# A change to a kernel

A Trainium2 kernel in raw Bass. Each change is traced through the code before it is run; then its result is given, and at the end why.

## The inputs

The reference program's inputs, by name, type and shape:

~~~text
L0_attn_a_x: float32 [16, 256, 128]
L0_attn_a_A_log: float32 [4, 64]
L0_attn_a_Dp: float32 [4, 128]
L0_attn_a_W_in: float32 [4, 512, 128]
L0_attn_a_b_in: float32 [4, 512]
L0_attn_a_W_xp: float32 [4, 64, 256]
L0_attn_a_b_xp: float32 [4, 64]
L0_attn_a_W_dt: float32 [4, 128, 256]
L0_attn_a_b_dt: float32 [4, 128]
L0_attn_a_W_out: float32 [4, 128, 256]
L0_attn_a_b_out: float32 [4, 128]
L0_attn_a_W_qkv: float32 [4, 384, 128]
L0_attn_a_b_qkv: float32 [4, 384]
L0_attn_a_W_ao: float32 [4, 128, 128]
L0_attn_a_b_ao: float32 [4, 128]
L0_attn_a_g1: float32 [4, 128]
L0_attn_a_be1: float32 [4, 128]
L0_attn_a_g2: float32 [4, 128]
L0_attn_a_be2: float32 [4, 128]
L0_attn_a_W_f1: float32 [4, 512, 128]
L0_attn_a_b_f1: float32 [4, 512]
L0_attn_a_W_f2: float32 [4, 128, 512]
L0_attn_a_b_f2: float32 [4, 128]
L0_attn_b_Wq: float32 [128, 128]
L0_attn_b_bq: float32 [128]
L0_attn_b_Wk: float32 [128, 128]
L0_attn_b_bk: float32 [128]
L0_attn_b_Wv: float32 [128, 128]
L0_attn_b_bv: float32 [128]
L0_attn_b_Wo: float32 [128, 128]
L0_attn_b_bo: float32 [128]
L0_attn_b_sample_idx: int32 [35]
L0_ffn_router_w: float32 [128, 16]
L0_ffn_expert_bias: float32 [16]
L0_ffn_shared_w1: float32 [1, 128, 512]
L0_ffn_shared_w2: float32 [1, 128, 512]
L0_ffn_shared_w3: float32 [1, 512, 128]
L0_ffn_routed_w1: float32 [16, 128, 128]
L0_ffn_routed_w2: float32 [16, 128, 128]
L0_ffn_routed_w3: float32 [16, 128, 128]
~~~

## The kernel

This version passes the check below. Parts that the changes do not touch are left out, as marked.

~~~python
from contextlib import ExitStack
import concourse.bass as bass
from concourse import mybir
F32 = mybir.dt.float32
F32R = mybir.dt.float32r
I32 = mybir.dt.int32
ALU = mybir.AluOpType
ACT = mybir.ActivationFunctionType
AX = mybir.AxisListType
ds = bass.ds
P = 128
BATCH, SEQ, D = 16, 256, 128
TOK = BATCH * SEQ
CH = 512
NC = TOK // CH
LAYERS, STATES, HEADS, DH = 4, 64, 16, 8
# ... lines 17 to 23 left out
QSCALE = 1.0 / DH ** 0.5
# ... lines 25 to 30 left out
GROUPS = 4
# ... lines 32 to 51 left out
def build_program(nc, x_d, mw_d, xp_d, tw_d, w12_d, gw_d, idx_d, out_d):
    ctx = ExitStack()
    with ctx:
# ... lines 55 to 67 left out
        xa = streams[:, 0:TOK]
# ... lines 69 to 89 left out
        def T(name, k=0, n=None):
            a, m = TW[name]
            return tw[:, a + k:a + k + (m if n is None else n)]
# ... lines 93 to 164 left out
        before = at("before", [P, ntile], where=w)
# ... lines 166 to 207 left out
        headrep = at("headrep", [P, ROWS // HEADS, HEADS], where=w)
        headrow = at("headrow", [ROWS, D], where=w)
        step16 = at("step16", [ROWS, ROWS // HEADS - 1], where=w)
# ... lines 211 to 225 left out
        hqk32 = at("hqk32", [P, 2, SEQ], where=w)
# ... lines 227 to 230 left out
        hmx = at("hmx", [P, 4, 2, HEADS], where=w)
        hrow = at("hrow", [P, 2, 2, SEQ], where=w)
        hhl = at("hhl", [P, 2, 2, HEADS], F32R, where=w)
# ... lines 234 to 245 left out
        headmask = at("headmask", [P, HEADS], where=w)
        kbd = at("kbd", [P, 2, HEADS, SC], where=w)
        qf = at("qf", [P, 2, SEQ], where=w)
        mxq = at("mxq", [P, 2, 2, HEADS], where=w)
        mall = at("mall", [P, 2, BATCH, HEADS], where=w)
        mrow = at("mrow", [P, 2, SEQ], where=w)
        mwork = at("mwork", [P, 2, SEQ], where=w)
        mtop = at("mtop", [P, 2, 8], where=w)
        mgt = at("mgt", [P, 2, SEQ], where=w)
        meq = at("meq", [P, 2, SEQ], where=w)
# ... lines 256 to 262 stand in the diff
        counted = {}
        def counter(name, n=1):
            s = sem(name)
            counted[s.name] = (s, n)
# ... lines 267 to 350 left out
        hd_qk = counter("hd_qk")
        hd_q = counter("hd_q", 2)
# ... lines 353 to 355 left out
        hd_scat = counter("hd_scat", 64)
        hd_am = counter("hd_am", 16)
        hd_max = [counter(f"hd_max{k}", 8 - 4 * k) for k in range(2)]
        hd_red = counter("hd_red", 4)
# ... lines 360 to 377 left out
        hd_bo = counter("hd_bo")
# ... lines 379 to 409 left out
        def nth(s, c, k=0):
            n = counted[s.name][1]
            return n * c + (n * CREDIT + k + 1)
        def every(s, c):
            n = counted[s.name][1]
            return n * c + n * (CREDIT + 1)
# ... lines 416 to 458 left out
        pe_steps = {0: 1, 1: 5, "samples": 3, "rows": 4}
# ... lines 460 to 462 left out
        def _(sp):
            for c in range(NC):
                sp.dma_start(res[:, c * CH:(c + 1) * CH], x_d[:, c * CH:(c + 1) * CH]).then_inc(chunk_in[c], 16)
            for s, n in counted.values():
                sp.sem_inc(s, CREDIT * n)
            def load_layer(l):
                sp.dma_start(mw[:, 0:MSPLIT], mw_d[ds(l, 1), :, 0:MSPLIT].rearrange("o p n -> (o p) n"))\
                  .then_inc(load_m, 16)
                for hb in range(2):
                    sp.dma_start(wxp[:, hb, :, hb * STATES:(hb + 1) * STATES],
                                 xp_d[ds(l, 1)].rearrange("o p k n -> (o p) k n")).then_inc(load_m, 16)
            def load_network(l):
                sp.dma_start(mw[:, MSPLIT:MCOLS], mw_d[ds(l, 1), :, MSPLIT:MCOLS].rearrange("o p n -> (o p) n"))\
                  .then_inc(load_f, 16)
            def load_attention(l):
                sp.dma_start(tw[:], tw_d[ds(l, 1)].rearrange("o p n -> (o p) n")).then_inc(load_t, 16)
            sp.dma_start(w12raw[:], w12_d).then_inc(load_g, 16)
            sp.wait_ge(setup_done, 1)
            load_layer(0)
            load_attention(0)
# ... lines 483 to 499 stand in the diff
                def send_max(b, r):
                    B = l * BATCH + b
                    sp.wait_ge(hd_mt, nth(hd_mt, B))
                    for part in range(2):
                        sp.dma_start(hqk[r][24 + part:P:32, :, 0].bitcast(F32),
# ... lines 505 to 517 stand in the diff
            with sp.Fori(0, LAYERS) as l:
                sp.wait_ge(m3_res, every(m3_res, l * NC + (NC - 1)))
                sp.sem_inc(waited, 1)
                load_layer(l + 1)
                sp.wait_ge(pool_step, cleared(l))
                sp.sem_inc(waited, 1)
                head_attention(l)
                sp.wait_ge(hd_ao, every(hd_ao, l * BATCH + (BATCH - 1)))
                sp.sem_inc(waited, 1)
                load_attention(l + 1)
                sp.wait_ge(f_out, every(f_out, l * NC + (NC - 1)))
                sp.sem_inc(waited, 1)
                load_network(l + 1)
            def experts(n):
# ... lines 532 to 535 left out
                for q in range(BATCHES // 2):
                    sp.wait_ge(slots_in[q % 2], every(slots_in[q % 2], n * (BATCHES // 4) + q // 2 - 1))
# ... lines 538 to 554 left out
            for b in range(BATCH):
                if b >= 2:
                    sp.wait_ge(rows_in[b % 2], 16 * (b // 2))
                sp.dma_start(srr[:, b, :], rank_d[b * HEADS:(b + 1) * HEADS, :].unsqueeze(0)
                             .broadcast_to([ROWS // HEADS, HEADS, SEQ])).then_inc(rows_in[b % 2], 16)
# ... lines 560 to 567 left out
        def _(pe):
            mm = nc.tensor.matmul
            def norm(n, src, ready=None, hooks=None):
                def quad(q):
                    def centered(k):
                        c = q * 4 + k
                        if ready:
                            ready(c)
                        pe.wait_ge(ln_unit, nth(ln_unit, n * NC + c - 4))
                        mm(ps[:, k, :], center[:], src[:, ds(c * CH, CH)], start=True, stop=True).then_inc(ln_cen, 1)
                    def variance(k):
                        C = n * NC + q * 4 + k
                        pe.wait_ge(ln_sq, nth(ln_sq, C))
                        pe.wait_ge(ln_log, nth(ln_log, C - 2))
                        mm(ps[:, 4 + k % 2, :], average[:], sq[:, k % 2, :], start=True, stop=True).then_inc(ln_var, 1)
                        if hooks and (q, k) in hooks:
                            hooks[q, k]()
                    centered(0)
                    centered(1)
                    centered(2)
                    variance(0)
                    centered(3)
                    for k in range(1, 4):
                        variance(k)
                if hooks:
                    quad(0)
                    quad(1)
                else:
                    with pe.Fori(0, 2) as q:
                        quad(q)
            def m1(l):
                with pe.Fori(0, NC // 2) as i:
                    for u in range(2):
                        C = l * NC + i * 2 + u
                        if u == 0:
                            pe.wait_ge(f_out, every(f_out, l * NC - 1))
# ... lines 604 to 611 left out
            def m2(l):
                with pe.Fori(0, NC // 2) as i:
                    for u in range(2):
                        C = l * NC + i * 2 + u
                        if u == 0:
                            pe.wait_ge(m1_evac, every(m1_evac, l * NC + (NC - 1)))
# ... lines 618 to 638 left out
            def m3(l):
                with pe.Fori(0, NC // 4) as i:
                    def states(k):
# ... lines 642 to 644 left out
                        for hb in range(2):
                            last = mm(ps[:, 4 + k % 2, hb * SEQ:(hb + 1) * SEQ], halfsum[:, hb, :],
                                      st[:, ds((i * 4 + k) * SEQ, SEQ)], start=True, stop=True)
# ... lines 648 to 656 left out
                    pe.wait_ge(m2_uin, every(m2_uin, l * NC + (NC - 1)))
# ... lines 658 to 665 left out
            def f(l):
# ... lines 667 to 693 left out
                    for half in range(2):
                        up(c, half)
                        if c > 0:
                            down(c - 1, half)
# ... lines 698 to 727 stand in the diff
                              hqk[r][32 * g:32 * g + 26, j, 1, kt * P:(kt + 1) * P],
                              hqk[r][32 * g:32 * g + 26, j, 0, :], start=True, stop=True)
                def values(b, j, r):
                    B = l * BATCH + b
# ... lines 732 to 735 left out
                    for kt in range(2):
                        for g in range(GROUPS):
# ... lines 738 to 741 left out
                def maxima(b):
                    pe.wait_ge(hd_mlo, nth(hd_mlo, l * BATCH + b))
                    for qt in range(2):
                        last = nc.tensor.transpose(ps[0:32, 7, qt * P:(qt + 1) * P],
                                                   hhl[:, qt].bitcast(F32).rearrange("p x h -> p (x h)"), ident[:])
                    last.then_inc(hd_tp, 1)
# ... lines 748 to 751 left out
                def out(b):
                    pe.wait_ge(hd_on, nth(hd_on, l * BATCH + b))
                    for x in range(2):
                        last = mm(ps[:, 7, 0:SEQ], T("wo", x * D, D), hon[:, x, :], start=x == 0, stop=x == 1)
                    last.then_inc(hd_aop, 1)
                def value_bias():
                    for x in range(2):
                        last = mm(ps[:, 7, 0:1], T("wo", x * D, D), T("bv", x, 1), start=x == 0, stop=x == 1)
                    last.then_inc(hd_bp, 1)
                def step(b, r, first=False, second=False, n1=True, n2=True, n3=True):
                    B = l * BATCH + b
                    for p in range(8):
                        if p == 0:
                            pe.wait_ge(hd_mx, every(hd_mx, B))
                        if p == 4 and n2:
                            pe.wait_ge(hd_scat, every(hd_scat, B + 2))
# ... lines 768 to 770 left out
                        if both:
                            freed(b + ahead, o)
                        for t in range(2):
                            if both:
                                for u in range(2):
                                    last = row(o + u, ra, t)
                                    if t == 1:
                                        last.then_inc(hd_am, 1)
# ... lines 779 to 781 left out
                        if p == 0 and n3:
# ... lines 783 to 786 left out
                            project_qk(b + 3)
                        if p == 1 and not first:
                            values(b - 1, 3, (r + 3) % 4)
                        if p == 2 and not second:
                            if n3:
                                pe.wait_ge(hd_q, nth(hd_q, B + 3, 1))
# ... lines 793 to 797 left out
                        if p == 4 and not first:
                            if second:
                                pe.wait_ge(hd_q, nth(hd_q, B + 3, 1))
# ... lines 801 to 803 left out
                        if p == 5:
                            if n1:
                                if first:
                                    pe.wait_ge(hd_q, nth(hd_q, B + 3, 1))
                                else:
                                    pe.wait_ge(hd_ln, nth(hd_ln, B - 1))
                                maxima(b + 1)
# ... lines 811 to 818 left out
                                out(b - 1)
                def last():
                    values(15, 3, 3)
                def first_qk():
# ... lines 823 to 836 stand in the diff
                    pe.wait_ge(hd_ao, nth(hd_ao, l * BATCH + 14))
                    sums(15)
                def last_out():
# ... lines 840 to 863 stand in the diff
                    step()
            def router(n, c):
                def step():
                    pe.wait_ge(ln_unit, nth(ln_unit, n * NC + c))
                    for t in range(4 * c, 4 * c + 4):
                        last = mm(ps[:, 6, t * EXPERTS:(t + 1) * EXPERTS], xa[:, t * P:(t + 1) * P], G("router"),
# ... lines 870 to 875 left out
            def tokens(n):
                for c in range(NC):
                    bank = (0, 1, 2, 3, 7)[c % 5]
                    pe.wait_ge(e_ev, nth(e_ev, evicted(n, max(c - 5, -1))))
                    for t in range(4):
                        last = nc.tensor.transpose(ps[:, bank, t * P:(t + 1) * P],
                                                   xa[:, c * CH + t * P:c * CH + (t + 1) * P], ident[:])
# ... lines 883 to 889 left out
            def shared(n):
                pe.wait_ge(w3_set, n + 1)
                pe.wait_ge(e_ev, nth(e_ev, evicted(n, NC - 1)))
                def up(c, u, k):
# ... lines 894 to 900 left out
                    for bank, wh, wl, done in ((0, w1h, w1l, e_h), (2, w2h, w2l, e_g)):
                        o = ps[:, bank + s, :]
# ... lines 903 to 913 left out
                def pair(i, more):
# ... lines 915 to 924 left out
            def routed(n):
                def turn(g, q, k):
                    pe.wait_ge(slots_in[k // 2], every(slots_in[k // 2], n * (BATCHES // 4) + q))
# ... lines 928 to 997 left out
            def choose():
# ... lines 999 to 1003 left out
                def project(b, u):
                    pe.wait_ge(b_qf, nth(b_qf, b - 2))
                    mm(ps[:, u, 0:SEQ], T("wq"), streams[:, ds(b * SEQ, SEQ)], start=True, stop=True).then_inc(b_q, 1)
                project(0, 0)
                project(1, 1)
                with pe.Fori(0, BATCH // 2) as i:
                    for u in range(2):
# ... lines 1011 to 1013 left out
                        for qt in range(2):
                            pe.wait_ge(b_m, nth(b_m, b - 1, qt))
# ... lines 1016 to 1020 left out
                pe.wait_ge(b_m, every(b_m, BATCH - 1))
# ... lines 1022 to 1030 left out
                mm(ps[:, 4, 0:BATCH], T("wv"), xsum[:], start=True, stop=True).then_inc(sb_rank, 1)
            def sparse():
                def project_qk(b):
                    pe.wait_ge(sb_ql, nth(sb_ql, b - 1))
                    pe.wait_ge(sb_k, nth(sb_k, b - 1))
                    for qt in range(2):
                        at0 = b * SEQ + qt * P
                        mm(ps[:, 0, qt * P:(qt + 1) * P], xa[:, at0:at0 + P], T("wq"), start=True, stop=True)
                    mm(ps[:, 0, SEQ:CH], T("wk"), xa[:, b * SEQ:(b + 1) * SEQ], start=True, stop=True).then_inc(sb_qk, 1)
# ... lines 1040 to 1084 left out
                def context(b, bank=1):
# ... lines 1086 to 1090 left out
                    for t in range(TILES):
                        mm(ps[:, bank, 0:SEQ], sobh[:, t, :], soht[:, b % 2, t, :], start=t == 0, stop=False)
                        last = mm(ps[:, bank, 0:SEQ], sobl[:, t, :], soht[:, b % 2, t, :], start=False,
                                  stop=t == TILES - 1)
                    last.then_inc(sb_cx, 1)
                def out(b, bank=1, at0=0):
# ... lines 1097 to 1099 left out
                    mm(ps[:, bank, at0:at0 + SEQ], T("wo", 0, D), sctx[:], start=True, stop=True).then_inc(sb_out, 1)
                project_qk(0)
                project_v(0)
                pe.wait_ge(mask_ready, 1)
                for g in range(2):
                    for qt in range(2):
                        last = nc.tensor.transpose(ps[:, 2, (2 * g + qt) * P:(2 * g + qt + 1) * P],
                                                   mwork[:, g, qt * P:(qt + 1) * P], ident[:])
                last.then_inc(sb_rank, 1)
                for b in range(BATCH + 1):
# ... lines 1110 to 1113 left out
                    if b + 1 < BATCH:
                        project_qk(b + 1)
# ... lines 1116 to 1127 left out
            norm(0, res, ready=lambda c: pe.wait_ge(chunk_in[c], 16), hooks={"apart": None})
            gate(pe, LN0)
            gate(pe, SPLIT)
            with pe.Fori(0, LAYERS) as l:
                pe.wait_ge(load_m, l * 48 + 48)
                pe.sem_inc(waited, 1)
                m1(l)
                m2(l)
                m3(l)
# ... lines 1137 to 1143 stand in the diff
                norm(l * 2 + 2, xa, ready=lambda c: pe.wait_ge(hd_ao, nth(hd_ao, l * BATCH + c * 2 + 1)),
                     hooks={(0, 0): end[0], (0, 1): end[1]})
                pe.wait_ge(load_f, l * 16 + 16)
                pe.sem_inc(waited, 1)
                f(l)
            gate(pe, STAGE_A)
            pe.wait_ge(load_g, 32)
            norm(9, res, ready=lambda c: pe.wait_ge(add_res, nth(add_res, c)), hooks=routers(9))
# ... lines 1152 to 1155 left out
            norm(10, res)
# ... lines 1157 to 1160 left out
            norm(11, res, ready=lambda c: pe.wait_ge(hd_ao, nth(hd_ao, LAYERS * BATCH + (c * 2 + 1 if c != 1 else BATCH - 2))),
                 hooks={**routers(11), (0, 0): last[0], (0, 1): last[1]})
# ... lines 1163 to 1167 left out
        def _(act):
            A = nc.scalar.activation
            def norm(n, hooks=None):
                def quad(q):
                    def square(k):
                        C = n * NC + q * 4 + k
                        act.wait_ge(ln_cen, nth(ln_cen, C))
                        act.wait_ge(ln_var, nth(ln_var, C - 2))
                        A(sq[:, k % 2, :], ps[:, k, :], ACT.Square).then_inc(ln_sq, 1)
                    square(0)
                    square(1)
                    for k in range(4):
                        C = n * NC + q * 4 + k
                        act.wait_ge(ln_var, nth(ln_var, C))
                        act.wait_ge(ln_rstd, nth(ln_rstd, C - 2))
                        A(logv[:, k % 2, :], ps[:, 4 + k % 2, :], ACT.Ln, bias=acol[:, 3:4]).then_inc(ln_log, 1)
                        if k < 2:
                            square(k + 2)
                        act.wait_ge(ln_log, nth(ln_log, C))
                        act.wait_ge(ln_unit, nth(ln_unit, C - 2))
                        A(rstd[:, k % 2, :], logv[:, k % 2, :], ACT.Exp, scale=-0.5).then_inc(ln_rstd, 1)
                        if hooks and (q, k) in hooks:
                            hooks[q, k]()
                if hooks:
                    quad(0)
                    quad(1)
                else:
                    with act.Fori(0, 2) as q:
                        quad(q)
            def m1(l):
                act.preload_act_table(ACT.Silu)
                with act.Fori(0, NC // 2) as i:
                    for u in range(2):
                        C = l * NC + i * 2 + u
                        for o in range(4):
# ... lines 1203 to 1205 left out
                            dst = xi[:, o, ds((i * 2 + u) * CH, CH)] if o < 2 else sres[:, u, o - 2, :]
                            A(dst, ps[:, 4 * u + o, :], ACT.Silu, bias=M("b_in", o, 1)).then_inc(m1_evac, 1)
            def m2(l):
                A(acol[:, 0:1], M("A_log"), ACT.Exp).then_inc(acol_exp, 1)
                act.wait_ge(acol_neg, l + CREDIT + 1)
                act.sem_inc(waited, 1)
                with act.Fori(0, NC // 2) as i:
                    for u in range(2):
# ... lines 1214 to 1216 left out
                        A(absd[:, u, :], ps[:, u, :], ACT.Abs, bias=M("b_dt")).then_inc(m2_abs, 1)
# ... lines 1218 to 1221 left out
                        A(logd[:, u, :], absd[:, u, :], ACT.Ln, bias=1.0).then_inc(m2_log, 1)
# ... lines 1223 to 1227 left out
            def m3(l):
                A(acol[:, 2:3], M("Dp"), ACT.Identity, bias=1.0).then_inc(acol_skip, 1)
                act.wait_ge(acol_skip, l + CREDIT + 1)
                act.sem_inc(waited, 1)
                with act.Fori(0, NC // 2) as i:
                    for u in range(2):
                        act.wait_ge(m3_res, nth(m3_res, l * NC + i * 2 + u - 2))
                        A(xd[:, u, :], xa[:, ds((i * 2 + u) * CH, CH)], ACT.Identity, scale=acol[:, 2:3],
                          bias=M("b_out")).then_inc(m3_skip, 1)
            def f(l):
                act.preload_act_table(ACT.Gelu)
                for c in range(NC):
                    C = l * NC + c
                    for half in range(2):
                        k = 2 * (c % 2) + half
                        act.wait_ge(f_low, nth(f_low, C - 1, half))
                        act.wait_ge(f_acc, nth(f_acc, C - 2, half))
                        for q in range(2):
                            o = 2 * half + q
                            act.wait_ge(f_h, nth(f_h, C, o))
# ... lines 1248 to 1259 stand in the diff
                    A(hvx[r][:].rearrange("p t g j c -> p (t g j c)").rearrange("p (x c) -> p x c", c=64)
                      [:, :, 0:48].rearrange("p x (y c) -> p x y c", c=8)[:, :, 0:6:5, :],
                      ps[:, 7, 0:SEQ].rearrange("p (x y d) -> p x y d", y=2, d=DH), ACT.Copy).then_inc(hd_v, 1)
                def max_rows(b):
                    B = l * BATCH + b
                    act.wait_ge(hd_tp, nth(hd_tp, B))
                    act.wait_ge(hd_mx, every(hd_mx, B - 1))
# ... lines 1267 to 1287 left out
                def copy_row(b, o):
                    B = l * BATCH + b
                    act.wait_ge(hd_am, nth(hd_am, B, o))
                    act.wait_ge(hd_red, nth(hd_red, B, o // 4 - 2))
                    A(hrow[:, o // 4 % 2].rearrange("p t k -> p (t k)"), ps[:, 1, :], ACT.Copy).then_inc(hd_max[1], 1)
                def step(b, r, first=False, second=False, n1=True, n2=True, n3=True):
                    for p in range(8):
                        ahead, o = (1, 8 + 2 * p) if p < 4 else (2, 2 * p - 8)
                        if p % 2 == 1 and (n1 if p < 4 else n2):
                            copy_row(b + ahead, o + 1)
# ... lines 1298 to 1305 left out
                                reciprocal(b - 1)
                        if p == 7 and not first and n1:
                            reciprocal(b - 1)
                def first_v():
# ... lines 1310 to 1316 stand in the diff
                if part == "end":
                    return [last_reciprocal]
                evac_qk(2)
# ... lines 1320 to 1327 stand in the diff
                A(xh[:, u, :], streams[:, ds(c * CH, CH)], ACT.Copy).then_inc(e_xh, 1)
            def experts(n):
                act.wait_ge(pe_step, pe_steps[n])
                A(sg[:].rearrange("p t e -> p (t e)"), ps[:, 6, :], ACT.Sigmoid).then_inc(act_step, 1)
                for c in range(NC):
                    bank = (0, 1, 2, 3, 7)[c % 5]
                    act.wait_ge(e_t, nth(e_t, turned(n, c)))
                    rows = ps[:, bank, :].rearrange("p (t d) -> p t d", t=4)
                    A(xtok[0][:, 4 * c:4 * c + 4, 0:D], rows, ACT.Copy)
                    A(xtok[1][:, 4 * c:4 * c + 4, 0:D], rows, ACT.Copy).then_inc(e_ev, 1)
# ... lines 1338 to 1341 left out
                def pair(i, more):
# ... lines 1343 to 1354 left out
                with act.Fori(0, NC // 2 - 1) as i:
                    pair(i, True)
                pair(NC // 2 - 1, False)
# ... lines 1358 to 1370 left out
                def gated(g, q, k, first):
# ... lines 1372 to 1374 left out
                    for b in range(4):
                        last = A(ys[:, k, b, :], ps[:, 6 + k % 2, b * P:(b + 1) * P], ACT.Copy,
                                 scale=xslot[:, ds(g * 4 + b, 1), D + 1])
# ... lines 1378 to 1393 left out
            def sparse():
                def evacuate(b):
# ... lines 1396 to 1399 left out
                    A(skt[:, b % 2, :], ps[:, 0, SEQ:CH], ACT.Identity, bias=T("bk")).then_inc(sb_k, 1)
# ... lines 1401 to 1404 left out
                def exps(b):
# ... lines 1406 to 1408 left out
                    for t in range(TILES):
                        A(spr[:, t, :], ps[0:ROWS, s + t // 2, (t % 2) * SEQ:(t % 2 + 1) * SEQ], ACT.Exp,
                          bias=snm[:, t:t + 1], scale=QSCALE).then_inc(sb_exp, 1)
# ... lines 1412 to 1422 left out
                def context(b, bank=1):
                    act.wait_ge(sb_cx, nth(sb_cx, b))
                    act.wait_ge(sb_out, nth(sb_out, b - 1))
                    A(sctx[:], ps[:, bank, 0:SEQ], ACT.Identity, bias=vmean[:, b:b + 1]).then_inc(sb_ctx, 1)
# ... lines 1427 to 1444 left out
            norm(0)
# ... lines 1446 to 1450 left out
            with act.Fori(0, LAYERS) as l:
                act.wait_ge(load_m, l * 48 + 48)
                act.sem_inc(waited, 1)
                m1(l)
                act.preload_act_table_set("natural_log_exp_and_others")
                m2(l)
# ... lines 1457 to 1463 stand in the diff
                act.sem_inc(waited, 1)
                f(l)
            gate(act, STAGE_A)
            act.preload_act_table_set("natural_log_exp_and_others")
            norm(9)
# ... lines 1469 to 1471 left out
            norm(10)
# ... lines 1473 to 1475 left out
            for g in range(2):
                A(ksg[:, 8 * g:8 * g + 8, :], ps[:, g, 0:8 * SC].rearrange("p (b s) -> p b s", s=SC), ACT.Identity,
                  bias=T("bk")).then_inc(sampled, 1)
            with act.Fori(0, BATCH // 2) as i:
                for u in range(2):
# ... lines 1481 to 1483 left out
                    A(qf[:, u, :], ps[:, u, 0:SEQ], ACT.Identity, bias=T("bq")).then_inc(b_qf, 1)
            act.wait_ge(sb_rank, 2)
            A(vmean[:], ps[:, 4, 0:BATCH], ACT.Identity, bias=T("bv", 0, 1), scale=1.0 / SEQ)
            norm(11, hooks={(0, 0): sparse()})
# ... lines 1488 to 1490 left out
        def _(dve):
# ... lines 1492 to 1497 left out
            def norm(n, dst=None, added=False, gain=None, hooks=None):
                if added:
                    with dve.Fori(0, NC) as c:
                        V.tensor_tensor(res[:, ds(c * CH, CH)], res[:, ds(c * CH, CH)], xa[:, ds(c * CH, CH)],
                                        ALU.add).then_inc(add_res, 1)
                def quad(q):
                    def multiply(k):
                        C = n * NC + q * 4 + k
                        dve.wait_ge(ln_rstd, nth(ln_rstd, C))
                        if dst is None:
                            dve.wait_ge(ln_aff, nth(ln_aff, C - NC - 2))
                            o = unit[:, k % 2, :]
                        else:
                            o = dst[:, ds((q * 4 + k) * CH, CH)]
                        V.tensor_tensor(o, ps[:, k, :], rstd[:, k % 2, :], ALU.mult).then_inc(ln_unit, 1)
                    def affine(k):
                        if dst is None:
                            dve.wait_ge(ln_unit, nth(ln_unit, n * NC + q * 4 + k))
                            V.tensor_scalar(xa[:, ds((q * 4 + k) * CH, CH)], unit[:, k % 2, :], M(gain[0]), M(gain[1]),
                                            ALU.mult, ALU.add).then_inc(ln_aff, 1)
                        if hooks and (q, k) in hooks:
                            hooks[q, k]()
                    def ahead(k):
                        if hooks and ("before", q, k) in hooks:
                            hooks["before", q, k]()
                        multiply(k)
                    if dst is None:
                        for k in range(4):
                            ahead(k)
                            affine(k)
                    else:
                        ahead(0)
                        for k in range(4):
                            if k < 3:
                                ahead(k + 1)
                            affine(k)
                if hooks:
                    quad(0)
                    quad(1)
                else:
                    with dve.Fori(0, 2) as q:
                        quad(q)
# ... lines 1540 to 1604 left out
            def f(l):
# ... lines 1606 to 1610 left out
                def out(c):
                    dve.wait_ge(f_acc, nth(f_acc, l * NC + c, 1))
                    V.scalar_tensor_tensor(xa[:, c * CH:(c + 1) * CH], ps[:, 4 + c % 2, :], M("b_f2"),
                                           xa[:, c * CH:(c + 1) * CH], ALU.add, ALU.add).then_inc(f_out, 1)
# ... lines 1615 to 1617 left out
                dve.wait_ge(ln_aff, every(ln_aff, l * (2 * NC) + (2 * NC - 1)))
# ... lines 1619 to 1628 left out
            def head_attention(l, part="middle"):
                def maxima(b, o, r):
                    B = l * BATCH + b
                    j, g = ORDER[o] // 4, ORDER[o] % 4
                    dve.wait_ge(hd_am, nth(hd_am, B, o))
                    V.tensor_reduce(hmx[:, r, :, 4 * g + j], ps[:, o % 2, :].rearrange("p (t k) -> p t k", t=2), AX.X,
                                    ALU.max).then_inc(hd_max[0], 1)
                def two_maxima(b, o, r, bank=0):
                    B = l * BATCH + b
                    j, g = ORDER[o] // 4, ORDER[o] % 4
                    dve.wait_ge(hd_am, nth(hd_am, B, o + 1))
                    V.tensor_reduce(hmx[:, r].rearrange("p t (g j) -> p g t j", j=4)[:, g:g + 2, :, j],
                                    ps[:, bank:bank + 2, :].rearrange("p x (t k) -> p x t k", t=2), AX.X, ALU.max)\
                     .then_inc(hd_max[0], 1)
                def copied_maxima(b, o, r):
                    B = l * BATCH + b
                    j, g = ORDER[o] // 4, ORDER[o] % 4
                    dve.wait_ge(hd_max[1], nth(hd_max[1], B, o // 4))
                    V.tensor_reduce(hmx[:, r, :, 4 * g + j], hrow[:, o // 4 % 2], AX.X, ALU.max).then_inc(hd_red, 1)
                def evac_qk(b):
                    B = l * BATCH + b
                    dve.wait_ge(hd_qk, nth(hd_qk, B))
                    dve.wait_ge(hd_parts, nth(hd_parts, B - 1))
                    V.tensor_tensor(hqk32[:], ps[:, 7, :].rearrange("p (a n) -> p a n", a=2),
                                    T("bq", 0, 2).unsqueeze(2).broadcast_to([P, 2, SEQ]), ALU.add).then_inc(hd_q, 2)
                def lay_v(b, r):
                    B = l * BATCH + b
                    dve.wait_ge(hd_vp, nth(hd_vp, B))
                    V.tensor_copy(hvx[r][:].rearrange("p t g j c -> p (t g j c)").rearrange("p (x c) -> p x c", c=64)
                                  [:, :, 0:48].rearrange("p x (y c) -> p x y c", c=8)[:, :, 0:6:5, :],
                                  ps[:, 7, 0:SEQ].rearrange("p (x y d) -> p x y d", y=2, d=DH)).then_inc(hd_v, 1)
                def add_out(b):
                    B = l * BATCH + b
                    dve.wait_ge(hd_aop, nth(hd_aop, B))
                    V.scalar_tensor_tensor(xa[:, ds(b * SEQ, SEQ)], ps[:, 7, 0:SEQ], hbo[:],
                                           xa[:, ds(b * SEQ, SEQ)], ALU.add, ALU.add).then_inc(hd_ao, 1)
                def step(b, r, first=False, second=False, n1=True, n2=True, n3=True):
                    for p in range(8):
                        ahead, o, ra = (1, 8 + 2 * p, (r + 1) % 4) if p < 4 else (2, 2 * p - 8, (r + 2) % 4)
                        if n1 if p < 4 else n2:
                            if p % 2 == 0:
                                two_maxima(b + ahead, o, ra)
                            else:
                                maxima(b + ahead, o, ra)
                                copied_maxima(b + ahead, o + 1, ra)
                        if p == 0 and n3:
                            evac_qk(b + 3)
                        if p == 2 and not second:
                            add_out(b - 2)
                        if p == 6 and n1:
                            lay_v(b + 1, (r + 1) % 4)
                        if p == 7 and not n1:
# ... lines 1681 to 1694 stand in the diff
                link(V.tensor_tensor(se[:], sg[:], G("ebias").unsqueeze(1).broadcast_to([P, ntile, EXPERTS]), ALU.add))
                for t in range(ntile):
                    last = V.max(m8[:, t, :], se[:, t, :])
                link(last)
# ... lines 1699 to 1745 left out
            def split(n, c, u):
                dve.wait_ge(e_xh, nth(e_xh, in_chunk(n, c)))
                V.tensor_tensor(xl[:, u, :], streams[:, ds(c * CH, CH)], xh[:, u, :].bitcast(F32), ALU.subtract)\
# ... lines 1749 to 1755 left out
            def experts(n):
# ... lines 1757 to 1759 left out
                def pair(i, more):
# ... lines 1761 to 1818 left out
            def choose():
# ... lines 1820 to 1827 left out
                with dve.Fori(POOL_FIVES, SAMPLES // 5) as g:
                    at_ = [dve.value_load(idx_c[0:1, ds(g * 5 + k, 1)], min_val=0, max_val=SEQ - 1) for k in range(5)]
                    for k in range(5):
                        V.tensor_copy(xg[:, :, ds(g * 5 + k, 1)], xn[:, :, ds(at_[k], 1)]).then_inc(column_copied, 1)
# ... lines 1832 to 1843 left out
                with dve.Fori(0, BATCH // 2) as i:
                    for u in range(2):
                        b = i * 2 + u
                        for qt in range(2):
                            s = ps[:, 2 + 2 * qt:4 + 2 * qt, 0:8 * SC].rearrange("p g (h s) -> p g h s", s=SC)
                            dve.wait_ge(b_s, nth(b_s, b, qt))
                            dve.wait_ge(b_m, nth(b_m, b - 1, qt))
                            V.tensor_reduce(mxq[:, u, qt, :].rearrange("p (g h) -> p g h", g=2), s[:, :, :, 0:SAMPLES],
                                            AX.X, ALU.max).then_inc(b_mx, 1)
                            dve.wait_ge(b_mx, nth(b_mx, b, qt))
# ... lines 1854 to 1856 left out
                dve.wait_ge(pe_step, pe_steps["rows"])
# ... lines 1858 to 1888 left out
            def sparse():
# ... lines 1890 to 1916 left out
                def maxima(b):
                    s = score_bank(b)
                    for x, n in enumerate((2, 2, 1)):
                        dve.wait_ge(sb_sc, nth(sb_sc, b, x))
                        last = V.tensor_reduce(smx[:, 2 * x:2 * x + n],
                                               ps[0:ROWS, s + x, 0:n * SEQ].rearrange("p (t k) -> p t k", k=SEQ), AX.X,
                                               ALU.max)
                    link(last)
                    V.tensor_scalar(snm[:], smx[:], -QSCALE, None, ALU.mult).then_inc(sb_nm, 1)
# ... lines 1926 to 1976 left out
            with dve.Fori(0, LAYERS) as l:
                dve.wait_ge(load_m, l * 48 + 48)
                dve.sem_inc(waited, 1)
# ... lines 1980 to 1983 left out
                dve.sem_inc(waited, 1)
                dve.wait_ge(load_t, l * 16 + 16)
                dve.sem_inc(waited, 1)
# ... lines 1987 to 1989 left out
                norm(l * 2 + 2, gain=("g2", "be2"),
                     hooks={(0, 2): end[0],
# ... lines 1992 to 2006 left out
        def _(pool):
            G_ = nc.gpsimd
            def weight_parts(high, low, w, step, ready):
                G_.tensor_copy(high[:], w).then_inc(split_step, 1)
                pool.wait_ge(split_step, step)
                pool.sem_inc(waited, 1)
# ... lines 2013 to 2016 left out
            def clear_values(l):
# ... lines 2018 to 2021 left out
                pool.sem_inc(waited, 1)
# ... lines 2023 to 2026 left out
            def head_attention(l):
                def copy_x(b):
                    B = l * BATCH + b
                    pool.wait_ge(hd_vp, nth(hd_vp, B - 1))
                    pool.sem_inc(waited, 1)
                    G_.tensor_copy(hxs[:], xa[:, ds(b * SEQ, SEQ)]).then_inc(hd_xs, 1)
                def parts(b):
                    B = l * BATCH + b
                    pool.wait_ge(hd_q, nth(hd_q, B, 1))
                    pool.wait_ge(hd_spill, every(hd_spill, B - 1))
                    pool.sem_inc(waited, 1)
# ... lines 2038 to 2049 left out
                def split_max(b, r):
                    B = l * BATCH + b
                    pool.wait_ge(hd_max[0], nth(hd_max[0], B, 7))
                    pool.wait_ge(hd_max[1], nth(hd_max[1], B, 3))
                    pool.wait_ge(hd_red, nth(hd_red, B, 3))
                    pool.wait_ge(hd_tp, nth(hd_tp, B - 1))
                    pool.sem_inc(waited, 1)
# ... lines 2057 to 2077 left out
                pool.wait_ge(ln_aff, every(ln_aff, l * (2 * NC) + (NC - 1)))
# ... lines 2079 to 2145 left out
            with pool.Fori(0, LAYERS) as l:
                pool.wait_ge(m2_u, every(m2_u, l * NC + (NC - 1)))
                pool.sem_inc(waited, 1)
                clear_heads()
                pool.wait_ge(m3_y, every(m3_y, l * NC + (NC - 1)))
                pool.sem_inc(waited, 1)
# ... lines 2152 to 2154 left out
                pool.sem_inc(waited, 1)
                pool.wait_ge(hd_ao, every(hd_ao, l * BATCH + (BATCH - 1)))
                pool.sem_inc(waited, 1)
# ... lines 2158 to 2160 left out
                pool.sem_inc(waited, 1)
# ... lines 2162 to 2172 left out
            G_.affine_select(out=step16[:], in_=step16[:], compare_op=ALU.is_ge, fill=0.0, base=-HEADS,
                             pattern=[[-HEADS, ROWS // HEADS - 1]], channel_multiplier=1).then_inc(pool_step, 1)
# ... lines 2175 to 2177 left out
            G_.affine_select(out=headmask[:], in_=headmask[:], compare_op=ALU.is_ge, fill=0.0, base=0,
                             pattern=[[-DH, HEADS]], channel_multiplier=1).then_inc(pool_step, 1)
            pool.wait_ge(pool_step, cleared(LAYERS - 1) + 4)
            G_.affine_select(out=headmask[:], in_=headmask[:], compare_op=ALU.is_ge, fill=0.0, base=DH - 1,
                             pattern=[[DH, HEADS]], channel_multiplier=-1).then_inc(pool_step, 1)
            pool.wait_ge(pool_step, cleared(LAYERS - 1) + 5)
            G_.tensor_copy(headrep[:], headmask[:].unsqueeze(1).broadcast_to([P, ROWS // HEADS, HEADS])).then_inc(pool_step, 1)
            pool.wait_ge(idx_ready, 1)
            xn = xa[:].rearrange("p (b s) -> p b s", s=SEQ)
            with pool.Fori(0, POOL_FIVES) as g:
                at_ = [pool.value_load(idx_c[0:1, ds(g * 5 + k, 1)], min_val=0, max_val=SEQ - 1) for k in range(5)]
                for k in range(5):
                    G_.tensor_copy(xg[:, :, ds(g * 5 + k, 1)], xn[:, :, ds(at_[k], 1)]).then_inc(column_taken, 1)
# ... lines 2191 to 2203 left out
            pool.wait_ge(hd_ao, every(hd_ao, LAYERS * BATCH + BATCH - 1))
            experts(1)
            gate(pool, EXP_F2)
def kernel(**inputs):
# ... lines 2208 to 2225 left out
    for l in range(LAYERS):
# ... lines 2227 to 2231 left out
        wq, wk, wv = (m["W_qkv"][l][k * D:(k + 1) * D].T for k in range(3))
# ... lines 2233 to 2258 left out
~~~

## The check

Each version is built for the chip and then run in the instruction-level simulator with its race detector on. The run must end, and the outputs must be finite and agree with the reference within bounds. A version can fail by a data race, a semaphore race, a deadlock, NaN or inf, wrong values, a read of memory that it has not written, or a refusal by the build. The simulator fills memory that was never written with NaN and refuses most reads of bytes that still belong to an earlier tile. The race detector takes semaphore waits and drains, with what follows from them, as order. Queue order serves between TensorE's matmuls and transposes, except in the row-tile case below; on another engine it does not order a compute instruction's write after an earlier compute instruction's read, whatever the distance. It also counts as data races, when nothing orders them, two engines on one PSUM bank and 32-partition quadrant, reads included; two matmuls from different row tiles of one tiling mode into one bank and quadrant; and two Pool instructions in which different Q7 cores both read or both write the same 16 partitions, the cores being counted from each operand's start partition. A wait on an engine's compute instruction covers its earlier compute instructions. Most reads of SBUF or PSUM bytes last written under another tensor's name are refused, padding included.

## Change 1, to the kernel above

~~~diff
--- before.py
+++ after.py
@@ -256,7 +256,7 @@
         mcum = at("mcum", [P, 2, SEQ], where=w)
         mneed = at("mneed", [P, 2], where=w)
         ps = ctx.enter_context(nc.psum_tensor("ps", [P, 8, CH], F32))
-        hqk_d = nc.dram_tensor("hqk_scratch", (4, GROUPS, DH, 3, 2, SEQ), F32, kind="Internal").ap()
+        hqk_d = nc.dram_tensor("hqk_scratch", (2, 4, GROUPS, DH, 3, 2, SEQ), F32, kind="Internal").ap()
         slot_d = nc.dram_tensor("slot_scratch", (SLOTS * RANK, ROW), F32, kind="Internal").ap()
         back_d = nc.dram_tensor("back_scratch", (2 * TOK + SPARE * P, D), F32, kind="Internal").ap()
         rank_d = nc.dram_tensor("rank_scratch", (BATCH * HEADS, SEQ), F32, kind="Internal").ap()
@@ -483,17 +483,17 @@
             load_network(0)
             sp.dma_start(gw[:], gw_d).then_inc(load_g, 16)
             def head_attention(l):
-                def spill(b):
+                def spill(b, r):
                     B = l * BATCH + b
                     sp.wait_ge(hd_parts, nth(hd_parts, B))
-                    sp.wait_ge(hd_scat, every(hd_scat, B - 1))
-                    sp.dma_start(hqk_d.rearrange("j g d t a n -> (j g d) (t a n)"),
+                    sp.wait_ge(hd_scat, every(hd_scat, B - 2))
+                    sp.dma_start(hqk_d[r % 2].rearrange("j g d t a n -> (j g d) (t a n)"),
                                  hqks[:].bitcast(F32).rearrange("p t a n -> p (t a n)")).then_inc(hd_spill, 16)
                 def scatter(b, r):
                     B = l * BATCH + b
                     sp.wait_ge(hd_spill, every(hd_spill, B))
                     sp.wait_ge(hd_sc, nth(hd_sc, B - 4, 7))
-                    rows = hqk_d.rearrange("j g d t a n -> g (d t) j (a n)")
+                    rows = hqk_d[r % 2].rearrange("j g d t a n -> g (d t) j (a n)")
                     for g in range(GROUPS):
                         sp.dma_start(hqk[r][32 * g:32 * g + 24].bitcast(F32).rearrange("p j a n -> p j (a n)"), rows[g])\
                           .then_inc(hd_scat, 16)
@@ -505,13 +505,13 @@
                                      hmt[16 * part:16 * part + 16].bitcast(F32)).then_inc(hd_mx, 16)
                 def step(b, r, first=False, second=False, n1=True, n2=True, n3=True):
                     if n3:
-                        spill(b + 3)
+                        spill(b + 3, (r + 3) % 4)
                     if n1:
                         send_max(b + 1, (r + 1) % 4)
                     if n3:
                         scatter(b + 3, (r + 3) % 4)
                 for b in range(3):
-                    spill(b)
+                    spill(b, b)
                     scatter(b, b)
                 send_max(0, 0)
                 heads(sp, step, lambda: None)
@@ -698,30 +698,30 @@
                 down(NC - 1, 0)
                 down(NC - 1, 1)
             def head_attention(l, part="middle"):
-                def project_qk(b):
-                    B = l * BATCH + b
-                    mm(ps[:, 7, 0:SEQ], T("wq"), xa[:, ds(b * SEQ, SEQ)], start=True, stop=True)
-                    mm(ps[:, 7, SEQ:CH], T("wk"), xa[:, ds(b * SEQ, SEQ)], start=True, stop=True).then_inc(hd_qk, 1)
+                def project_qk(b, bank=7):
+                    mm(ps[:, bank, 0:SEQ], T("wq"), xa[:, ds(b * SEQ, SEQ)], start=True, stop=True)
+                    mm(ps[:, bank, SEQ:CH], T("wk"), xa[:, ds(b * SEQ, SEQ)], start=True, stop=True).then_inc(hd_qk, 1)
                 def project_v(b):
                     pe.wait_ge(hd_xs, nth(hd_xs, l * BATCH + b))
                     for t in range(2):
                         last = mm(ps[:, 7, t * P:(t + 1) * P], hxs[:, t * P:(t + 1) * P], T("wv"),
                                   start=True, stop=True)
                     last.then_inc(hd_vp, 1)
-                def row(o, r, qt, banks=2):
+                def row(o, r, qt, bank=0):
                     j, g = ORDER[o] // 4, ORDER[o] % 4
-                    return mm(ps[:, o % banks, qt * SEQ:(qt + 1) * SEQ],
+                    return mm(ps[:, bank + o % 2, qt * SEQ:(qt + 1) * SEQ],
                               hqk[r][32 * g:32 * g + 24, j, 0, qt * P:(qt + 1) * P],
                               hqk[r][32 * g:32 * g + 24, j, 1, :], start=True, stop=True)
                 def freed(b, o):
                     pe.wait_ge(hd_max[0], nth(hd_max[0], l * BATCH + b, o // 2 - 1))
                     if o % 4 == 0:
                         pe.wait_ge(hd_max[1], nth(hd_max[1], l * BATCH + b, o // 4 - 1))
-                def rows(b, o, r):
-                    if o % 2 == 0:
-                        freed(b, o)
-                    row(o, r, 0)
-                    row(o, r, 1).then_inc(hd_am, 1)
+                def first_rows(pair):
+                    b, o = pair // 8, 2 * pair % HEADS
+                    pe.wait_ge(hd_max[0], nth(hd_max[0], l * BATCH, pair - 3))
+                    for u in range(2):
+                        row(o + u, b, 0, 2 * (pair % 3))
+                        row(o + u, b, 1, 2 * (pair % 3)).then_inc(hd_am, 1)
                 def score(s, r, kt):
                     j, g = s // 4, s % 4
                     return mm(ps[:, 2 + g, kt * SEQ:(kt + 1) * SEQ],
@@ -823,14 +823,12 @@
                     pe.wait_ge(m3_res, every(m3_res, l * NC + (NC - 1)))
                     pe.wait_ge(ln_aff, nth(ln_aff, l * (2 * NC)))
                     project_qk(0)
+                    project_qk(1, 6)
                 def first_v():
                     pe.wait_ge(hd_q, nth(hd_q, l * BATCH, 1))
                     project_v(0)
-                def second_qk():
+                def third_qk():
                     pe.wait_ge(hd_v, nth(hd_v, l * BATCH))
-                    project_qk(1)
-                def third_qk():
-                    pe.wait_ge(hd_q, nth(hd_q, l * BATCH + 1, 1))
                     pe.wait_ge(ln_aff, nth(ln_aff, l * (2 * NC) + 1))
                     project_qk(2)
                 def last_sums():
@@ -840,24 +838,22 @@
                     pe.wait_ge(hd_ln, nth(hd_ln, l * BATCH + 15))
                     out(15)
                 if part == "begin":
-                    return [first_qk, first_v, second_qk, third_qk]
+                    return [first_qk, first_v, third_qk]
                 if part == "end":
                     return [last_sums, last_out]
                 pe.wait_ge(ln_aff, every(ln_aff, l * (2 * NC) + (NC - 1)))
                 pe.wait_ge(hd_scat, every(hd_scat, l * BATCH))
-                for o in range(HEADS):
-                    if o == 8:
+                for pair in range(8):
+                    if pair == 4:
                         pe.wait_ge(hd_q, nth(hd_q, l * BATCH + 2, 1))
                         value_bias()
-                    if o % 2 == 0:
-                        pe.wait_ge(hd_max[0], nth(hd_max[0], l * BATCH, o // 2 - 3))
-                    row(o, 0, 0, 6)
-                    row(o, 0, 1, 6).then_inc(hd_am, 1)
-                pe.wait_ge(hd_bo, nth(hd_bo, l))
-                maxima(0)
+                    first_rows(pair)
                 pe.wait_ge(hd_scat, every(hd_scat, l * BATCH + 1))
-                for o in range(8):
-                    rows(1, o, 1)
+                for pair in range(8, 12):
+                    if pair == 11:
+                        pe.wait_ge(hd_bo, nth(hd_bo, l))
+                        maxima(0)
+                    first_rows(pair)
                 heads(pe, step, last)
             def all_of(steps):
                 for step in steps:
@@ -1137,7 +1133,7 @@
                 pe.wait_ge(load_t, l * 16 + 16)
                 begin = head_attention(l, "begin")
                 norm(l * 2 + 1, xa, ready=lambda c: pe.wait_ge(m3_res, nth(m3_res, l * NC + c)),
-                     hooks={(0, 2): begin[0], (1, 0): begin[1], (1, 2): begin[2], (1, 3): begin[3]})
+                     hooks={(0, 2): begin[0], (1, 0): begin[1], (1, 2): begin[2]})
                 pe.wait_ge(ln_unit, every(ln_unit, l * (2 * NC) + (2 * NC - 1)))
                 head_attention(l)
                 end = head_attention(l, "end")
@@ -1248,12 +1244,12 @@
                             A(hidh[:, k, q, :], ps[:, o, :], ACT.Gelu, bias=M("b_f1", o, 1))
                             A(hid[:, half, q, :], ps[:, o, :], ACT.Gelu, bias=M("b_f1", o, 1)).then_inc(f_g, 1)
             def head_attention(l, part="middle"):
-                def evac_qk(b):
+                def evac_qk(b, bank=7):
                     B = l * BATCH + b
                     act.wait_ge(hd_qk, nth(hd_qk, B))
                     act.wait_ge(hd_parts, nth(hd_parts, B - 1))
                     for a, bias in enumerate(("bq", "bk")):
-                        A(hqk32[:, a, :], ps[:, 7, a * SEQ:(a + 1) * SEQ], ACT.Identity, bias=T(bias)).then_inc(hd_q, 1)
+                        A(hqk32[:, a, :], ps[:, bank, a * SEQ:(a + 1) * SEQ], ACT.Identity, bias=T(bias)).then_inc(hd_q, 1)
                 def lay_v(b, r):
                     B = l * BATCH + b
                     act.wait_ge(hd_vp, nth(hd_vp, B))
@@ -1310,7 +1306,7 @@
                     act.wait_ge(pool_step, cleared(l))
                     lay_v(0, 0)
                 if part == "begin":
-                    return [lambda: evac_qk(0), first_v, lambda: evac_qk(1)]
+                    return [lambda: evac_qk(0), lambda: evac_qk(1, 6), first_v]
                 def last_reciprocal():
                     logarithm(15)
                     reciprocal(15)
@@ -1320,8 +1316,6 @@
                 act.wait_ge(hd_bp, nth(hd_bp, l))
                 A(hbo[:], ps[:, 7, 0:1], ACT.Identity, bias=T("bo")).then_inc(hd_bo, 1)
                 max_rows(0)
-                copy_row(1, 3)
-                copy_row(1, 7)
                 heads(act, step, lambda: raw(15))
             def split(n, c, u):
                 act.wait_ge(e_w, nth(e_w, in_block(n, c - 2, SHARED - 1)))
@@ -1457,7 +1451,7 @@
                 m3(l)
                 act.wait_ge(load_t, l * 16 + 16)
                 begin = head_attention(l, "begin")
-                norm(l * 2 + 1, hooks={(0, 2): begin[0], (1, 1): begin[1], (1, 3): begin[2]})
+                norm(l * 2 + 1, hooks={(0, 2): begin[0], (1, 0): begin[1], (1, 1): begin[2]})
                 head_attention(l)
                 norm(l * 2 + 2, hooks={(0, 0): head_attention(l, "end")[0]})
                 act.wait_ge(load_f, l * 16 + 16)
@@ -1681,14 +1675,13 @@
                             add_out(b - 1)
                 if part == "end":
                     return [lambda: add_out(15)]
-                for o in range(0, HEADS, 2):
-                    two_maxima(0, o, 0, o % 6)
-                dve.sem_inc(hd_max[1], 4)
-                dve.sem_inc(hd_red, 4)
-                for o in range(0, 8, 4):
-                    two_maxima(1, o, 1)
-                    maxima(1, o + 2, 1)
-                    copied_maxima(1, o + 3, 1)
+                for pair in range(12):
+                    two_maxima(pair // 8, 2 * pair % HEADS, pair // 8, 2 * (pair % 3))
+                    if pair == 7:
+                        dve.sem_inc(hd_max[1], 4)
+                        dve.sem_inc(hd_red, 4)
+                dve.sem_inc(hd_max[1], 2)
+                dve.sem_inc(hd_red, 2)
                 heads(dve, step, lambda: None)
             def gates(n):
                 dve.wait_ge(act_step, act_steps[n])
~~~

### Trace

1. Hunks, in order.
 - `hqk_d` gains a leading dimension of 2.
 - SP: `spill(b, r)` writes `hqk_d[r % 2]` and waits `every(hd_scat, B - 2)` instead of `B - 1`. `scatter` reads `hqk_d[r % 2]`. The callers pass r.
 - PE: `project_qk` takes a bank, `row` takes a base bank, and `first_rows(pair)` replaces `rows`.
 - PE: `first_qk` also projects batch 1 into bank 6, and `second_qk` goes, with its wait on `hd_q` for batch 1.
 - PE: the opening runs 12 pairs over banks 0 to 5, with `maxima(0)` before pair 11. The norm hooks lose (1, 3).
 - ACT: `evac_qk` takes a bank, the begin list is reordered, two `copy_row` calls are removed, and the hooks are (0, 2), (1, 0), (1, 1).
 - DVE: 12 `two_maxima`, plus increments of `hd_max[1]` and `hd_red` by 4 and then 2.

2. Scratch indices. `spill(b + 3, (r + 3) % 4)` and `scatter(b + 3, (r + 3) % 4)` use the same r, and the opening uses r = b for 0, 1, 2. With r = b mod 4, half b % 2 is used, so spill(b) overwrites what scatter(b - 2) read. The new rearranges act on a six-dimensional slice and keep the former shapes. Each half is fully written by its spill before its scatter, which waits `every(hd_spill, B)`.

3. DVE counts. `hd_max[0]` has 8 per batch. Pairs 0 to 7 give batch 0 its 8, and pairs 8 to 11 give batch 1 four; the removed code gave 2 per four rows, also four for eight rows. `hd_max[1]` and `hd_red` have 4 per batch. The increments of 4 fill batch 0, and the 2 replace two `copy_row` and two `copied_maxima`. The counts agree.

4. Can ACT's next increment of `hd_max[1]` mix with DVE's 2? In step 0, p = 1, `copy_row(1, 11)` waits `hd_am` for row 11. PE issues that row after `freed(1, 8)` at p = 0, which has o % 4 == 0 and waits `nth(hd_max[1], 1, 1)`, thus both increments of DVE. The wait inside `freed` closes this. Apart from SP's credit, `hd_red` is incremented by DVE alone in the printed lines.

5. PSUM banks in the opening. Pair 0 takes banks 0 and 1, pair 1 takes 2 and 3, pair 2 takes 4 and 5, pair 3 takes 0 and 1 again after `nth(hd_max[0], B0, 0)`, the maximum of pair 0. Pair 8 waits k = 5 for banks 4 and 5; pair 11 waits k = 8, which is the first maximum of batch 1, pair 8. From pair 3 on, each wait names the previous reader of that bank pair. Then `freed(1, 8)` waits k = 3 of batch 1, the maximum of pair 11, so all six banks have been read before the rows of step 0. The scores into banks 2 to 5 are issued in partly hidden lines; `freed` is printed ahead of the `for t` loop.

6. Bank 7 and `maxima(0)` at pair 11. It waits `hd_mlo` of batch 0, which Pool's `split_max(0)` gives after the eight maxima and the increments made at pair 7. Nothing of pair 11 is needed, so there is no cycle here. `hd_bo` covers the read of the value bias in bank 7.

7. Bank 6 and the removed wait. Bank 6 holds qk of batch 1 until `evac_qk(1, 6)`; the norm's printed matmuls use banks 0 to 5. `third_qk` writes bank 7 after `hd_v` of batch 0, so V has been read out, and qk of batch 0 was read before `project_v(0)` through `hd_q`. Batch 1 lies in chunk 0, which `nth(ln_aff, l * (2 * NC))` covers.

8. Can ACT block at (1, 0)? `evac_qk(1, 6)` waits `hd_parts` of batch 0 before the remaining exponentials of that quad. Pool's `parts(0)` waits `hd_q` and `hd_spill`. Pool also has a wait on all of `ln_aff`; whether `parts(0)` stands before it is in left-out lines. If it stood after, ACT would hold up the norm that Pool awaits. `copy_x(0)` must stand before that wait for `lay_v(0)` to have worked at (1, 1), but `parts(0)` stays undecided.

9. Does relaxing the scatter wait keep `hd_scat` unambiguous? Each scatter adds 4 × 16 = 64 to one semaphore. Opening on SP, leaving out the credit:
 - spill(0), scatter(0): 64 increments in flight.
 - spill(1) waits `hd_parts(1)` and `every(hd_scat, -1)`, which does not include scatter(0).
 - scatter(1) waits `every(hd_spill, 1)` and `hd_sc` of batch -3: another 64 in flight.
 - spill(2) waits `every(hd_scat, 0)`, value 64.
 
 Is scatter(0) finished before scatter(1) starts, by another path? `hd_spill(1)` follows `hd_parts(1)`, which needs `hd_q(1)` and `hd_spill(0)`. `hd_q(1)` needs `hd_qk(1)` and `hd_parts(0)`, and `hd_qk(1)` now comes from `first_qk` directly after batch 0. None of these waits contains `hd_scat` of batch 0. Formerly spill(1) waited `every(hd_scat, B - 1)`, which was that order.

10. So the value 64 can be made from scatter(0) and scatter(1) together, say 60 and 4. The Trainium skill's DMA page states that completion is not FIFO per issuing engine and that two DMAs in flight on one semaphore let a wait pass before the earlier one has landed. Two waits are exposed: SP's in spill(2), and PE's `pe.wait_ge(hd_scat, every(hd_scat, l * BATCH))` before the first rows.

11. Steady state, for comparison. In step B, scatter(B + 3) follows `send_max(B + 1)`, which waits `hd_mt`; that follows PE's `maxima(b + 1)` at p = 5, after p = 4 waited `every(hd_scat, B + 2)`. There the scatters are serialized. The hole is the opening of each layer: scatter(1) against scatter(0), and scatter(2) against scatter(1), since spill(2) waits only for batch 0 and PE waits `every(hd_scat, l * BATCH + 1)`.

12. Weighing. The shared `hd_scat` with two unordered scatters in flight shows in printed lines on every schedule, starting in layer 0. The ambiguous wait is the first thing a detector would name. The hang of step 8 rests on hidden lines and ranks below. The forecast is a semaphore race on `hd_scat`.

Verdict before the run: it fails with a semaphore race (chance of passing: 10 in 100).

### Result

The version failed with a semaphore race.

~~~text
SemaphoreRace: SP (I-412) increments semaphore 199:hd_scat from 320 to 336 and is not ordered after PE (I-19065)'s wait for it >= 320, which can be met by SP (I-383) (incremented it to 272), SP (I-384) (incremented it to 288), SP (I-385) (incremented it to 304), SP (I-386) (incremented it to 320) and also by SP (I-384) (incremented it to 288), SP (I-385) (incremented it to 304), SP (I-386) (incremented it to 320) and this update: on hardware the wait may pass after either.
~~~

## Trying a fix

Steps 9 and 10 found this: `I-383` to `I-386` are `scatter(0)`, reaching 320, PE's `I-19065` is the opening wait, and `I-412`, which goes to 336, is likely `scatter(1)`. `scatter` itself must wait for its predecessor's whole count, which also closes the `scatter(2)` case.

~~~diff
--- before.py
+++ after.py
@@ -494,4 +494,5 @@
                     sp.wait_ge(hd_spill, every(hd_spill, B))
                     sp.wait_ge(hd_sc, nth(hd_sc, B - 4, 7))
+                    sp.wait_ge(hd_scat, every(hd_scat, B - 1))
                     rows = hqk_d[r % 2].rearrange("j g d t a n -> g (d t) j (a n)")
                     for g in range(GROUPS):
~~~

Each batch's four `hd_scat` increments now follow all 64 of the batch before, so every wait on a batch boundary has one meaning. The spill may still be issued while the previous scatter runs, through the other half. The added wait depends only on DMAs already issued by SP, so it adds no cycle, and no count changes. The remaining risk is another fault behind this one, such as the hang of step 8 or a bank conflict in left-out lines. Chance of passing: 82 in 100.

The patched version passed the check.

The run confirms that the wait inside `scatter` closes the race, and it shows no hang or bank conflict behind it; the patched version was not run on a chip. The patch cures the fault. It keeps the overlap of a spill with the previous scatter. It leaves `every(hd_scat, B - 2)` in `spill` redundant. The message names `I-412` as the first increment after the 64 of `scatter(0)`, and in the printed code the next group on `hd_scat` is `scatter(1)`.

## Why change 1 failed

The rule that decides the case agrees with the message and the DMA page of the Trainium skill: a later DMA's increment on the same semaphore that the wait does not count must be ordered after the wait, or after the increments that the wait counts.

Before the change, `every(hd_scat, B - 1)` in `spill` gave that order. It guarded the single scratch buffer and, with scatter(1) after spill(1), also kept the scatters apart. Doubling `hqk_d` removed the need for the first only.

By the message the wait is ambiguous on hardware too, and the page reports stale reads in a test program where two DMAs in flight shared a semaphore. This kernel was not run on a chip.

The trace in hindsight. The forecast was right. Steps 9 and 10 decided it and hold. The 64 there leaves out the credit; with CREDIT 4 it is the message's 320. One detail of step 1 is false: the removed wait on `hd_q` for batch 1 stood in the old `third_qk`, while `second_qk` waited on `hd_v`, and that wait stays in the new `third_qk`. The forecast does not rest on it.

Step 8 left a possible hang open on left-out lines. The patched version keeps the same ACT hooks and ran to its end, so the simulator shows no hang there. Step 11's steady-state order rests on the unseen increment of `hd_mt`. Step 10's second exposed wait, in spill(2), is not named in the message; in the patched version scatter(1)'s new wait orders it as well.

To carry over. When a scratch buffer is doubled and the wait before its refill is loosened by one round, check whether that wait was also what kept successive DMA groups on one completion semaphore apart.
